# A change to a kernel

A Trainium2 kernel in raw Bass. Each change is traced through the code before it is run; then its result is given, and at the end why.

## The inputs

The reference program's inputs, by name, type and shape:

~~~text
x: float32 [8, 128, 256]
ctx_2048: float32 [8, 128, 256]
L0_xattn_encoding: float32 [2, 1, 1, 256, 8]
L0_xattn_Wq: float32 [128, 128]
L0_xattn_bq: float32 [128]
L0_xattn_Wk: float32 [128, 128]
L0_xattn_bk: float32 [128]
L0_xattn_Wv: float32 [128, 128]
L0_xattn_bv: float32 [128]
L0_xattn_Wm: float32 [128, 128]
L0_xattn_bm: float32 [128]
L0_ffn_gate_w: float32 [64, 256]
L0_ffn_w13: float32 [64, 256, 256]
L0_ffn_w2: float32 [64, 256, 128]
L1_ffn_router_w: float32 [16, 256]
L1_ffn_expert_bias: float32 [16]
L1_ffn_gate_proj: float32 [16, 256, 224]
L1_ffn_up_proj: float32 [16, 256, 224]
L1_ffn_down_proj: float32 [16, 224, 256]
~~~

## The kernel

This version passes the check below. Parts that the changes do not touch are left out, as marked.

~~~python
from contextlib import ExitStack
import numpy as np
import concourse.bass as bass
from concourse import mybir
P = 128
B = 8
D = 256
TOKENS = B * P
# ... lines 9 to 17 stand in the diff
I32 = mybir.dt.int32
U32 = mybir.dt.uint32
ALU = mybir.AluOpType
ACT = mybir.ActivationFunctionType
AX_X = mybir.AxisListType.X
class Layer:
    def __init__(self, name, experts, chosen, inter, unroll):
        self.name, self.experts, self.chosen, self.inter, self.unroll = name, experts, chosen, inter, unroll
        self.chunks = -(-inter // P)
        self.width = inter // self.chunks
        self.lists = TOKENS // P
        self.columns = experts * self.lists
        most = TOKENS * chosen // P + experts - 1
        self.tiles = -(-most // unroll) * unroll
        self.least = TOKENS * chosen // P
        assert self.width * self.chunks == inter and self.tiles <= P
LAYER0 = Layer("l0_", 64, 8, 128, 8)
LAYER1 = Layer("l1_", 16, 4, 224, 6)
class Link:
    def __init__(self, engine, semaphore):
        self.engine, self.semaphore, self.count = engine, semaphore, 0
    def __call__(self, instruction):
        self.count += 1
        instruction.then_inc(self.semaphore, 1)
        self.engine.wait_ge(self.semaphore, self.count)
class Space:
    def __init__(self, nc, stack, prefix):
        self.nc, self.stack, self.prefix = nc, stack, prefix
        self.semaphores = []
        stack.callback(self.clear)
    def sbuf(self, name, shape, dtype):
        return self.stack.enter_context(self.nc.sbuf_tensor(self.prefix + name, shape, dtype))
    def psum(self, name, shape, dtype=F32):
        return self.stack.enter_context(self.nc.psum_tensor(self.prefix + name, shape, dtype))
    def sem(self, name):
        self.semaphores.append(self.nc.alloc_semaphore(self.prefix + name))
        return self.semaphores[-1]
    def clear(self):
        if self.semaphores:
            self.nc.clear_and_free_semaphores(self.semaphores)
            self.nc.all_engine_barrier()
def normalise_stats(nc, link, x, stats, mean_var):
    link(nc.vector.bn_stats(stats[:], x))
    link(nc.vector.bn_aggr(mean_var[:, 0:2], stats[:]))
    link(nc.vector.tensor_scalar(mean_var[:, 1:2], mean_var[:, 1:2], EPS, None, ALU.add))
def reciprocal_root(nc, link, mean_var, work):
    bits, magic = work[:, 0:1].bitcast(I32), float(0x5F3759DF)
    link(nc.vector.tensor_scalar(work[:, 1:2].bitcast(I32), mean_var[:, 1:2].bitcast(I32), 1, None,
                                 ALU.logical_shift_right))
    link(nc.vector.tensor_scalar(bits, work[:, 1:2].bitcast(I32), -1.0, magic, ALU.mult, ALU.add))
    for _ in range(4):
        link(nc.vector.scalar_tensor_tensor(work[:, 1:2], work[:, 0:1], mean_var[:, 1:2], work[:, 0:1],
# ... lines 70 to 76 stand in the diff
        w_turned = s.sbuf("w_turned", [P, 2, P], F32)
        bias = s.sbuf("bias", [P, 7], F32)
        bias_turned = s.sbuf("bias_turned", [P, 2], F32)
        rot = s.sbuf("rot", [P, 2, D], F32)
        x_in = [s.sbuf(f"x_in{n}", [P, D], F32) for n in range(2)]
        c_in = [s.sbuf(f"c_in{n}", [P, D], F32) for n in range(2)]
        x_norm = [s.sbuf(f"x_norm{n}", [P, D], F32) for n in range(2)]
        stats = s.sbuf("stats", [P, 6], F32)
        mean_var = s.sbuf("mean_var", [P, 2], F32)
# ... lines 86 to 89 left out
        rest = [s.sbuf(f"rest{n}", [P, 2, D], F32) for n in range(2)]
        parts = [s.sbuf(f"parts{n}", [P, 2, PARTS, D], BF16) for n in range(2)]
        v_out = [s.sbuf(f"v_out{n}", [P, 2, H, VW], F32) for n in range(2)]
        ps_qk = [s.psum(f"ps_qk{n}", [P, 2, 2, D]) for n in range(2)]
        ps_v = [s.psum(f"ps_v{n}", [P, 2, P]) for n in range(2)]
        consts_loaded, link_v = s.sem("consts_loaded"), s.sem("link_v")
# ... lines 96 to 101 left out
        ones_set, v_kept = s.sem("ones_set"), s.sem("v_kept")
        block = stack.enter_context(nc.Block())
        @block.sync
        def _(sp):
            def load(b):
                if b >= 2:
                    sp.wait_ge(normed, b - 1)
                sp.dma_start(x_in[b % 2][:], x[b]).then_inc(x_loaded[b % 2], 16)
                if b >= 2:
                    sp.wait_ge(projected, b - 1)
                sp.dma_start(c_in[b % 2][:], ctx[b]).then_inc(c_loaded[b % 2], 16)
            sp.dma_start(x_in[0][:], x[0]).then_inc(x_loaded[0], 16)
            sp.dma_start(w[:], weights).then_inc(consts_loaded, 16)
            sp.dma_start(bias[:], biases).then_inc(consts_loaded, 16)
            sp.dma_start(c_in[0][:], ctx[0]).then_inc(c_loaded[0], 16)
            sp.dma_start(rot[:], rotary).then_inc(consts_loaded, 16)
            load(1)
            for b in range(B):
                n = b % 2
                if b + 2 < B:
                    load(b + 2)
                sp.wait_ge(v_kept, b + 1)
                sp.dma_start(values[b], v_out[n][:]).then_inc(stored[n], 16)
                sp.wait_ge(low_cut, b + 1)
                row = 0
                for i in range(PARTS):
                    m = PARTS - i
                    q_to = q_stack[b, row:row + m].rearrange("j p n -> p j n")
                    k_to = k_stack[b, row:row + m].rearrange("j p n -> p j n")
# ... lines 131 to 137 left out
        def _(pe):
# ... lines 139 to 155 left out
        def _(dve):
            link = Link(dve, link_v)
            def normalise(b):
# ... lines 159 to 164 left out
                nc.vector.tensor_scalar(x_norm[n][:], x_in[n][:], mean_var[:, 0:1], root[:, 0:1],
                                        ALU.subtract, ALU.mult).then_inc(normed, 1)
            normalise(0)
            dve.wait_ge(consts_loaded, 48)
            for t in range(2):
                to = w_turned[:, t, :].rearrange("p (j s h) -> p j s h", s=2, h=H)
                of = w[:, t, :].rearrange("p (j s h) -> p j s h", s=2, h=H)
                nc.vector.tensor_scalar(to[:, :, 0, :], of[:, :, 1, :], -1.0, None, ALU.mult)
                last = nc.vector.tensor_copy(to[:, :, 1, :], of[:, :, 0, :])
            last.then_inc(w_ready, 1)
            link(nc.vector.tensor_scalar(bias_turned[:], bias[:, 4:6], bias[:, 6:7], None, ALU.mult))
            for b in range(B):
# ... lines 177 to 181 left out
                    dve.wait_ge(summed, b)
                for t in range(2):
                    nc.vector.scalar_tensor_tensor(straight[:, t, :], ps_qk[n][:, t, 0, :], bias[:, t:t + 1],
                                                   rot[:, 0, :], ALU.add, ALU.mult)
                    last = nc.vector.scalar_tensor_tensor(turned[:, t, :], ps_qk[n][:, t, 1, :],
                                                          bias_turned[:, t:t + 1], rot[:, 1, :], ALU.add, ALU.mult)
                last.then_inc(roped, 1)
        @block.gpsimd
        def _(pool):
# ... lines 191 to 196 stand in the diff
                if b >= 2:
                    pool.wait_ge(low_cut, b - 1)
                nc.gpsimd.tensor_tensor(full[n][:], straight[:], turned[:], ALU.add).then_inc(summed, 1)
                pool.wait_ge(high_cut, b + 1)
                nc.gpsimd.tensor_tensor(rest[n][:], full[n][:], parts[n][:, :, 0, :], ALU.subtract).then_inc(rest_ready, 1)
                pool.wait_ge(mid_cut, b + 1)
# ... lines 203 to 208 stand in the diff
            for b in range(B):
                n = b % 2
# ... lines 211 to 285 stand in the diff
        def _(pool):
            nc.gpsimd.memset(zeros[:], 0.0).then_inc(zeros_set, 1)
            pool.wait_ge(zeros_set, 1)
# ... lines 289 to 410 stand in the diff
        self.rank = s.sbuf(n + "rank", [P, B, E], F32)
        self.index = s.sbuf(n + "index", [P, B, 8], F32)
        self.weight = s.sbuf(n + "weight", [P, B, 8], F32)
        self.before = s.sbuf(n + "before", [P, E], BF16)
        self.first_row = s.sbuf(n + "first_row", [P, E], F32)
class Consts:
    def __init__(self, s):
        self.identity = s.sbuf("identity", [P, P], F32)
        self.earlier = s.sbuf("earlier", [P, P], BF16)
        self.ones = s.sbuf("ones", [P, P], BF16)
        self.ramp = s.sbuf("ramp", [P, P], F32)
        self.number = s.sbuf("number", [P, 1], F32)
        self.token = s.sbuf("token", [P, B], I32)
class Routing:
    def __init__(self, nc, s, layer, kept, consts, gate, gate_bias, table, normed_dram):
        self.nc, self.layer, self.kept, self.consts, self.gate, self.gate_bias = nc, layer, kept, consts, gate, gate_bias
        self.table, self.normed_dram = table, normed_dram
        E = layer.experts
        self.spare = 8 - layer.chosen
        self.stats = s.sbuf("r_stats", [P, 6], F32)
        self.mean_var = s.sbuf("r_mean_var", [P, 2], F32)
        self.root = s.sbuf("r_root", [P, 2], F32)
        self.x_norm = [s.sbuf(f"r_norm{n}", [P, D], F32) for n in range(2)]
        self.x_turned = s.sbuf("r_turned_sb", [P, 2, P], F32)
        self.logits = s.sbuf("r_logits", [P, E], F32)
        self.top = s.sbuf("r_top", [P, 8], F32)
        self.minus_top = s.sbuf("r_minus_top", [P, 1], F32)
        self.expo = s.sbuf("r_expo", [P, E], F32)
        self.total = s.sbuf("r_total", [P, 1], F32)
        self.share = s.sbuf("r_share", [P, 1], F32)
        self.probs = s.sbuf("r_probs", [P, E + self.spare], F32)
        self.taken = s.sbuf("r_taken", [P, E + self.spare], F32)
        self.best = s.sbuf("r_best", [P, 8], F32)
        self.picks = s.sbuf("r_picks", [P, 8], F32)
        self.index = s.sbuf("r_index", [P, 8], U32)
        self.mask = s.sbuf("r_mask", [P, E], BF16)
        self.junk = s.sbuf("r_junk", [P, E], F32)
        self.place = s.sbuf("r_place", [P, 8], F32)
        self.place_int = s.sbuf("r_place_int", [P, 8], I32)
        self.column = s.sbuf("r_column", [P, 8], I32)
        self.address = [s.sbuf(f"r_address{n}", [P, 8], I32) for n in range(2)]
        self.ps_turned = s.psum("r_ps_turned", [P, 2, P])
        self.ps_logits = s.psum("r_ps_logits", [P, E])
        self.ps_rank = s.psum("r_ps_rank", [P, E])
        self.normed = s.sem("r_normed")
        self.stored = [s.sem(f"r_stored{n}") for n in range(2)]
        self.turned = s.sem("r_turned")
        self.turned_kept = s.sem("r_turned_kept")
        self.scored = s.sem("r_scored")
        self.top_known = s.sem("r_top_known")
        self.expo_ready = s.sem("r_expo_ready")
        self.mask_ready = s.sem("r_mask_ready")
        self.ranked = s.sem("r_ranked")
        self.rank_kept = s.sem("r_rank_kept")
        self.places_ready = s.sem("r_places_ready")
        self.scattered = [s.sem(f"r_scattered{n}") for n in range(2)]
    def dve_normalise(self, dve, link, b, x):
# ... lines 468 to 473 left out
        nc.vector.tensor_scalar(self.x_norm[n][:], x, self.mean_var[:, 0:1], self.root[:, 0:1],
                                ALU.subtract, ALU.mult).then_inc(self.normed, 1)
# ... lines 476 to 481 left out
    def pe_turn(self, pe, b):
# ... lines 483 to 485 left out
        for k in range(2):
            last = self.nc.tensor.transpose(self.ps_turned[:, k, :], self.x_norm[b % 2][:, k * P:(k + 1) * P],
                                            self.consts.identity[:])
        last.then_inc(self.turned, 1)
    def act_keep_turned(self, act, b):
# ... lines 491 to 493 left out
        self.nc.scalar.activation(self.x_turned[:], self.ps_turned[:], ACT.Copy).then_inc(self.turned_kept, 1)
# ... lines 495 to 502 left out
    def dve_softmax_top(self, dve, link, b):
        nc = self.nc
        dve.wait_ge(self.scored, b + 1)
        if self.gate_bias is None:
            link(nc.vector.tensor_copy(self.logits[:], self.ps_logits[:]))
        else:
            link(nc.vector.tensor_tensor(self.logits[:], self.ps_logits[:], self.gate_bias[:], ALU.add))
        link(nc.vector.max(self.top[:], self.logits[:]))
        nc.vector.tensor_scalar(self.minus_top[:], self.top[:, 0:1], -1.0, None, ALU.mult).then_inc(self.top_known, 1)
    def act_exponentials(self, act, b):
        act.wait_ge(self.top_known, b + 1)
        self.nc.scalar.activation(self.expo[:], self.logits[:], ACT.Exp, bias=self.minus_top[:, 0:1],
                                  accum_out=self.total[:, 0:1]).then_inc(self.expo_ready, 1)
    def dve_choose(self, dve, link, b):
# ... lines 517 to 523 left out
        link(nc.vector.tensor_scalar(self.probs[:, 0:E], self.expo[:], self.share[:, 0:1], None, ALU.mult))
# ... lines 525 to 532 left out
        if self.spare:
            link(nc.vector.reduce_sum(self.total[:], self.best[:, 0:chosen], AX_X))
            link(nc.vector.reciprocal(self.share[:], self.total[:]))
            link(nc.vector.tensor_scalar(weight[:, b, :], self.best[:], self.share[:, 0:1], None, ALU.mult))
# ... lines 537 to 542 left out
        last = self.nc.tensor.matmul(self.ps_rank[:], self.consts.earlier[:], self.mask[:], start=True, stop=b == 0)
# ... lines 544 to 546 left out
    def dve_places(self, dve, link, b):
# ... lines 548 to 554 left out
        else:
            nc.vector.tensor_tensor(kept.before[:], kept.before[:], self.mask[:], ALU.add).then_inc(self.rank_kept, 1)
        dve.wait_ge(self.rank_kept, 2 * b + 2)
        own_rank(nc, link, self.layer, self.consts.ramp, index, rank, self.junk, self.place)
# ... lines 559 to 566 left out
    def pool_scatter(self, pool, b):
        pool.wait_ge(self.places_ready, b + 1)
        for k in range(self.layer.chosen):
            to = bass.IndirectOffsetOnAxis(ap=self.address[b % 2][:, k:k + 1], axis=0)
# ... lines 571 to 583 left out
def setup_phase(nc, consts, consts_f, token_numbers, tables):
    with ExitStack() as stack:
        s = Space(nc, stack, "su_")
        loaded = s.sbuf("loaded", [P, 3, P], F32)
# ... lines 588 to 591 left out
        def _(sp):
            sp.dma_start(loaded[:], consts_f).then_inc(arrived, 16)
            sp.dma_start(consts.token[:], token_numbers).then_inc(arrived, 16)
            sp.wait_ge(made, 1)
            for layer, table in tables:
                sp.dma_start(table.rearrange("(p c) a -> p (c a)", p=P), zeros[:, 0:layer.columns]).then_inc(zeroed, 16)
            sp.wait_ge(zeroed, 16 * len(tables))
        @block.vector
        def _(dve):
            nc.vector.memset(zeros[:], 0).then_inc(made, 1)
            dve.wait_ge(arrived, 32)
            nc.vector.tensor_copy(consts.identity[:], loaded[:, 0, :]).then_inc(made, 1)
            nc.vector.tensor_copy(consts.earlier[:], loaded[:, 1, :]).then_inc(made, 1)
            nc.vector.tensor_copy(consts.ramp[:], loaded[:, 2, :]).then_inc(made, 1)
            nc.vector.memset(consts.ones[:], 1.0).then_inc(made, 1)
            nc.vector.reduce_sum(consts.number[:], loaded[:, 1, :], AX_X).then_inc(made, 1)
            dve.wait_ge(made, 6)
            nc.vector.tensor_scalar(consts.number[:], consts.number[:], -1.0, float(P - 1), ALU.mult, ALU.add).then_inc(made, 1)
            dve.wait_ge(made, 7)
def merge_phase(nc, consts, kept, x, weights, biases, attended, gate_dram, x_out, table, normed_dram):
    layer = LAYER0
    with ExitStack() as stack:
# ... lines 614 to 627 left out
        weights_loaded, link_v = s.sem("weights_loaded"), s.sem("link_v")
# ... lines 629 to 634 left out
        def _(sp):
            def load(b):
                n = b % 2
                if b >= 2:
                    sp.wait_ge(sums_turned, b - 1)
                sp.dma_start(sums_in[n][:], attended[b]).then_inc(in_loaded[n], 16)
                if b >= 2:
                    sp.wait_ge(x_ready, b - 1)
                sp.dma_start(x_in[n][:], x[b]).then_inc(in_loaded[n], 16)
            load(0)
            sp.dma_start(w[:], weights[:, 3, :]).then_inc(weights_loaded, 16)
            sp.dma_start(bias[:], biases).then_inc(weights_loaded, 16)
# ... lines 647 to 660 left out
        def _(pe):
# ... lines 662 to 690 left out
        def _(act):
# ... lines 692 to 704 left out
        def _(dve):
            link = Link(dve, link_v)
            dve.wait_ge(weights_loaded, 48)
            for b in range(B + 1):
# ... lines 709 to 712 left out
                if b < B:
# ... lines 714 to 719 left out
                    for half in range(2):
                        to = heads[:, half, :].rearrange("p (d g j) -> p g j d", g=4, j=4)
# ... lines 722 to 726 left out
                if b < B:
# ... lines 728 to 731 left out
                    nc.vector.scalar_tensor_tensor(x_new[n][:], ps_merged[:], bias[:, 3:4], x_in[n][:],
                                                   ALU.add, ALU.add).then_inc(x_ready, 1)
# ... lines 734 to 737 left out
        def _(pool):
# ... lines 739 to 741 left out
def tiles_phase(nc, layer, consts, kept, table, normed_dram, up_dram, down_dram, rows_out):
    with ExitStack() as stack:
        s = Space(nc, stack, layer.name)
        E, U, C, W = layer.experts, layer.unroll, layer.chunks, layer.width
# ... lines 746 to 754 left out
        rows = [s.sbuf(f"rows{u}", [P, D], F32) for u in range(U)]
# ... lines 756 to 761 left out
        ps_out = [s.psum(f"ps_out{n}", [P, D]) for n in range(2)]
# ... lines 763 to 765 left out
        column_copied, parted, turned, turned_kept, up_done, silu_done, inner_ready, down_done, out_kept = (
# ... lines 767 to 772 left out
        def apart(engine):
            engine.sem_inc(parted, 1)
        @block.sync
        def _(sp):
            last = groups(sp)
            def load(i, u):
                e = sp.value_load(tile_expert[0:1, bass.ds(i * U + u, 1)], min_val=0, max_val=E - 1)
                sp.dma_start(up_w[u][:], up_dram[bass.ds(e, 1)].rearrange("a p k n -> (a p) k n")).then_inc(weights_loaded[u], 16)
                sp.dma_start(down_w[u][:], down_dram[bass.ds(e, 1)].rearrange("a p k n -> (a p) k n")).then_inc(weights_loaded[u], 16)
# ... lines 782 to 788 left out
        def _(pool):
# ... lines 790 to 804 left out
        def _(pe):
# ... lines 806 to 812 left out
            def step(i, u, first=False):
# ... lines 814 to 822 left out
                for part in range(2):
                    for c in range(C):
                        at = (part * C + c) * W
# ... lines 826 to 837 left out
        def _(act):
            last = groups(act)
            def store(i, u):
                act.wait_ge(out_kept, i * U + u + 1)
                act.dma_start(rows_out[bass.ds(i * U + u, 1)].rearrange("a p n -> (a p) n"), out[u][:]).then_inc(stored[u], 16)
            def step(i, u, first=False):
                t = i * U + u
                act.wait_ge(turned, t + 1)
                nc.scalar.activation(x_turned[u % 2][:], ps_x[u % 2][:], ACT.Copy).then_inc(turned_kept, 1)
# ... lines 847 to 861 left out
        def _(dve):
# ... lines 863 to 865 left out
            def keep(i, u):
                dve.wait_ge(stored[u], i * 16 + 16)
                dve.wait_ge(down_done, i * U + u + 1)
                nc.vector.tensor_copy(out[u][:], ps_out[u % 2][:]).then_inc(out_kept, 1)
            def step(i, u, first=False):
# ... lines 871 to 873 left out
                nc.vector.tensor_tensor(inner[u % 2][:], silu[u % 2][:], ps_up[u % 2][:, 1, :], ALU.mult).then_inc(inner_ready, 1)
# ... lines 875 to 881 left out
def plan_tiles(nc, s, layer, consts, kept, table, lists, lists_loaded, tile_column, tile_expert, last_group_at):
    with ExitStack() as stack:
        s = Space(nc, stack, layer.name + "plan_")
        E, U = layer.experts, layer.unroll
# ... lines 886 to 895 left out
        counted, own_ready, rows_ready, link_v = (s.sem(n) for n in ("counted", "own_ready", "rows_ready", "link_v"))
        block = stack.enter_context(nc.Block())
        @block.sync
        def _(sp):
# ... lines 900 to 902 left out
        def _(pe):
# ... lines 904 to 906 left out
            nc.tensor.transpose(ps_row[0:1, 1, :], expert, consts.identity[:]).then_inc(rows_ready, 1)
        @block.vector
        def _(dve):
# ... lines 910 to 940 left out
class Gather:
    def __init__(self, nc, s, layer, kept, consts, rows_dram):
        self.nc, self.layer, self.kept, self.consts = nc, layer, kept, consts
        self.rows_dram = rows_dram.rearrange("t p n -> (t p) n")
        E = layer.experts
        self.rank = s.sbuf("g_rank", [P, E], F32)
        self.junk = s.sbuf("g_junk", [P, E], F32)
        self.place = s.sbuf("g_place", [P, 8], F32)
        self.row = [s.sbuf(f"g_row{n}", [P, 8], I32) for n in range(2)]
        self.rows = [s.sbuf(f"g_rows{n}", [P, layer.chosen, D], F32) for n in range(2)]
        self.rows_known = s.sem("g_rows_known")
        self.gathered = [s.sem(f"g_gathered{n}") for n in range(2)]
        self.summed = s.sem("g_summed")
    def dve_rows(self, dve, link, b):
# ... lines 955 to 959 left out
        nc.vector.tensor_copy(self.row[n][:], self.place[:]).then_inc(self.rows_known, 1)
# ... lines 961 to 970 left out
        nc, n, last = self.nc, b % 2, self.layer.chosen - 1
# ... lines 972 to 978 left out
def features_phase(nc, consts, kept0, kept1, x, ctx, ctx_turned, rows_dram, gate_dram, gate_bias_dram, x_out, table, normed_dram):
    layer = LAYER1
    scale = 1.0 / float(np.sqrt(D))
    with ExitStack() as stack:
# ... lines 983 to 993 left out
        top = s.sbuf("top", [P, 2], F32)
# ... lines 995 to 1001 left out
        ps_out = s.psum("ps_out", [P, D])
        gather = Gather(nc, s, LAYER0, kept0, consts, rows_dram)
        routing = Routing(nc, s, layer, kept1, consts, gate, gate_bias, table, normed_dram)
        gates_loaded, link_v = s.sem("gates_loaded"), s.sem("link_v")
        in_loaded = [s.sem(f"in_loaded{n}") for n in range(2)]
        x_stored = [s.sem(f"x_stored{n}") for n in range(2)]
        normed, scored, top_known, expo_ready, vals_ready, attended, x_ready = (
            s.sem(n) for n in ("normed", "scored", "top_known", "expo_ready", "vals_ready", "attended", "x_ready"))
        block = stack.enter_context(nc.Block())
        @block.sync
        def _(sp):
            def load(b):
                n = b % 2
                if b >= 2:
                    sp.wait_ge(attended, b - 1)
                sp.dma_start(x_in[n][:], x[b]).then_inc(in_loaded[n], 16)
                sp.dma_start(keys[n][:], ctx[b]).then_inc(in_loaded[n], 16)
                sp.dma_start(vals[n][:], ctx_turned[b]).then_inc(in_loaded[n], 16)
# ... lines 1020 to 1035 left out
        def _(pool):
# ... lines 1037 to 1044 left out
        def _(pe):
            pe.wait_ge(gates_loaded, 32)
            for b in range(B + 1):
# ... lines 1048 to 1059 left out
                if b < B:
# ... lines 1061 to 1063 left out
                    for c in range(2):
                        op = nc.tensor.matmul(ps_out[:], vals_shared[:, c, :], expo[:, c, :], start=c == 0, stop=c == 1)
                    op.then_inc(attended, 1)
# ... lines 1067 to 1069 left out
        def _(act):
            for b in range(B + 1):
                if b >= 1:
                    routing.act_keep_turned(act, b - 1)
                if b < B:
                    act.wait_ge(top_known, b + 1)
                    if b >= 1:
                        act.wait_ge(attended, b)
                    for c in range(2):
                        op = nc.scalar.activation(expo[:, c, :], ps_scores[:, c, :], ACT.Exp, bias=minus_top[:, c:c + 1],
                                                  scale=scale, accum_out=total[:, c:c + 1])
# ... lines 1081 to 1084 left out
        def _(dve):
            link = Link(dve, link_v)
# ... lines 1087 to 1089 left out
            for b in range(B + 1):
                n = b % 2
                if b < B:
# ... lines 1093 to 1101 left out
                    nc.vector.tensor_scalar(x_norm[:], x_sum[n][:], mean_var[:, 0:1], root[:, 0:1],
                                            ALU.subtract, ALU.mult).then_inc(normed, 1)
# ... lines 1104 to 1106 left out
                if b < B:
                    dve.wait_ge(scored, b + 1)
                    link(nc.vector.reduce_max(top[:], ps_scores[:], AX_X))
                    nc.vector.tensor_scalar(minus_top[:], top[:], -scale, None, ALU.mult).then_inc(top_known, 1)
                if b >= 1:
                    routing.dve_softmax_top(dve, link, b - 1)
                if b < B:
                    dve.wait_ge(expo_ready, b + 1)
                    link(nc.vector.reciprocal(share[:], total[:]))
                    for c in range(2):
                        op = nc.vector.tensor_scalar(vals_shared[:, c, :], vals[n][:, c, :], share[:, c:c + 1], None, ALU.mult)
# ... lines 1118 to 1120 left out
                if b < B:
                    dve.wait_ge(attended, b + 1)
                    if b >= 2:
                        dve.wait_ge(x_stored[n], 16 * (b // 2))
                    nc.vector.tensor_tensor(x_new[n][:], x_sum[n][:], ps_out[:], ALU.add).then_inc(x_ready, 1)
# ... lines 1126 to 1129 left out
def last_phase(nc, consts, kept, x, rows_dram, out):
    with ExitStack() as stack:
        s = Space(nc, stack, "ls_")
        x_in = [s.sbuf(f"x_in{n}", [P, D], F32) for n in range(2)]
        x_sum = [s.sbuf(f"x_sum{n}", [P, D], F32) for n in range(2)]
        gather = Gather(nc, s, LAYER1, kept, consts, rows_dram)
        link_v = s.sem("link_v")
        in_loaded = [s.sem(f"in_loaded{n}") for n in range(2)]
        stored = [s.sem(f"stored{n}") for n in range(2)]
        block = stack.enter_context(nc.Block())
        @block.sync
        def _(sp):
# ... lines 1142 to 1152 left out
        def _(pool):
# ... lines 1154 to 1156 left out
        def _(dve):
            link = Link(dve, link_v)
# ... lines 1159 to 1168 left out
def two_layers(nc, x, ctx, ctx_turned, consts_f, token_numbers, weights, biases, rotary, gate0, up0, down0,
# ... lines 1170 to 1172 left out
    q_stack = scratch("q_stack", [B, TERMS, P, D], BF16)
    k_stack = scratch("k_stack", [B, TERMS, P, D], BF16)
    values = scratch("values", [B, P, 2, H, VW])
    attended = scratch("attended", [B, P, 4, D])
    x_mid = [scratch(f"x_mid{n}", [B, P, D]) for n in range(2)]
    normed = [scratch(f"normed{n}", [TOKENS, D]) for n in range(2)]
    tables = [scratch(f"table{n}", [P * layer.columns, 1], I32) for n, layer in enumerate((LAYER0, LAYER1))]
    rows = [scratch(f"rows{n}", [layer.tiles, P, D]) for n, layer in enumerate((LAYER0, LAYER1))]
    with ExitStack() as stack:
# ... lines 1182 to 1190 stand in the diff
                       tables[1], normed[1])
        tiles_phase(nc, LAYER1, consts, kept1, tables[1], normed[1], up1, down1, rows[1])
        last_phase(nc, consts, kept1, x_mid[1], rows[1], out)
def laid_out(x, ctx_2048, L0_xattn_encoding, L0_xattn_Wq, L0_xattn_bq, L0_xattn_Wk, L0_xattn_bk, L0_xattn_Wv,
             L0_xattn_bv, L0_xattn_Wm, L0_xattn_bm, L0_ffn_gate_w, L0_ffn_w13, L0_ffn_w2, L1_ffn_router_w,
             L1_ffn_expert_bias, L1_ffn_gate_proj, L1_ffn_up_proj, L1_ffn_down_proj):
    at = np.arange(P)
    identity = np.eye(P, dtype=np.float32)
    earlier = (at[:, None] < at[None, :]).astype(np.float32)
    ramp = np.broadcast_to(at.astype(np.float32), (P, P))
    sign = np.where(at // H % 2 == 0, -1.0, 1.0).astype(np.float32)
    swap = at ^ H
    bq, bk = L0_xattn_bq, L0_xattn_bk
    rotary = np.repeat(L0_xattn_encoding[:, 0, 0].transpose(2, 0, 1), H, axis=0)
# ... lines 1205 to 1208 left out
    up1 = np.concatenate([L1_ffn_gate_proj, L1_ffn_up_proj], axis=2)
    return {
        "x": x,
        "ctx": ctx_2048,
        "ctx_turned": ctx_2048.transpose(0, 2, 1).reshape(B, 2, P, P).transpose(0, 2, 1, 3),
        "consts_f": np.stack([identity, earlier, ramp], axis=1),
        "token_numbers": (at[:, None] + P * np.arange(B)[None, :]).astype(np.int32),
        "weights": np.stack([w.T for w in (L0_xattn_Wq, L0_xattn_Wk, L0_xattn_Wv, L0_xattn_Wm)], axis=1),
        "biases": np.stack([bq, bk, L0_xattn_bv, L0_xattn_bm, bq[swap], bk[swap], sign], axis=1),
        "rotary": rotary,
        "gate0": gates(L0_ffn_gate_w),
        "up0": by_contraction(L0_ffn_w13.transpose(0, 2, 1)),
        "down0": L0_ffn_w2.transpose(0, 2, 1).reshape(LAYER0.experts, 1, P, D).transpose(0, 2, 1, 3),
        "gate1": gates(L1_ffn_router_w),
        "gate1_bias": np.broadcast_to(L1_ffn_expert_bias, (P, LAYER1.experts)),
        "up1": by_contraction(up1),
        "down1": L1_ffn_down_proj.reshape(LAYER1.experts, LAYER1.chunks, LAYER1.width, D).transpose(0, 2, 1, 3),
    }
def kernel(**inputs):
# ... lines 1228 to 1231 left out
    for name, a in laid_out(**{k: np.asarray(v) for k, v in inputs.items()}).items():
        a = np.ascontiguousarray(a)
# ... lines 1234 to 1239 left out
~~~

## The check

Each version is built for the chip and then run in the instruction-level simulator with its race detector on. The run must end, and the outputs must be finite and agree with the reference within bounds. A version can fail by a data race, a semaphore race, a deadlock, NaN or inf, wrong values, a read of memory that it has not written, or a refusal by the build. The simulator fills memory that was never written with NaN and refuses most reads of bytes that still belong to an earlier tile.

## Change 1, to the kernel above

~~~diff
--- before.py
+++ after.py
@@ -9,9 +9,14 @@
 H = 16
 HD = P // H
 EPS = 1e-5
+WARM_UP = 24
 PARTS = 3
 TERMS = 6
 STACK = TERMS * HD
+TOP = 96
+ROWS = TOP + PARTS
+DEEP = 4
+ONES_PAIR = float(np.array([0x3F803F80], np.uint32).view(np.float32)[0])
 VW = 32
 F32 = mybir.dt.float32
 BF16 = mybir.dt.bfloat16
@@ -70,7 +75,27 @@
                                             ALU.mult, ALU.mult))
         link(nc.vector.tensor_scalar(work[:, 1:2], work[:, 1:2], -0.5, 1.5, ALU.mult, ALU.add))
         link(nc.vector.tensor_tensor(work[:, 0:1], work[:, 0:1], work[:, 1:2], ALU.mult))
-def project_phase(nc, x, ctx, weights, biases, rotary, q_stack, k_stack, values):
+class Operands:
+    def __init__(self, s, q_stack, k_stack, values):
+        self.q_stack, self.k_stack, self.values = q_stack, k_stack, values
+        self.q = [s.sbuf(f"q_in{n}", [ROWS, H * D], BF16) for n in range(DEEP)]
+        self.k = [s.sbuf(f"k_in{n}", [ROWS, H * D], BF16) for n in range(DEEP)]
+        self.v = [s.sbuf(f"v_in{n}", [P, 2, H, VW], F32) for n in range(DEEP)]
+        self.loaded = [s.sem(f"loaded{n}") for n in range(DEEP)]
+        self.rows_set = s.sem("rows_set")
+    def set_rows(self, nc, pool, n):
+        nc.gpsimd.memset(self.k[n][0:TOP].bitcast(F32), 0.0)
+        nc.gpsimd.memset(self.q[n][0:TOP].bitcast(F32), 0.0).then_inc(self.rows_set, 1)
+        pool.wait_ge(self.rows_set, 2 * n + 1)
+        nc.gpsimd.memset(self.k[n][TOP:ROWS].bitcast(F32), ONES_PAIR).then_inc(self.rows_set, 1)
+        pool.wait_ge(self.rows_set, 2 * n + 2)
+    def load(self, engine, b):
+        n = b % DEEP
+        for to, stack in ((self.q, self.q_stack), (self.k, self.k_stack)):
+            engine.dma_start(to[n][0:STACK, :], stack[b].rearrange("t (d h) n -> (t d) (h n)", h=H)).then_inc(self.loaded[n], 16)
+        engine.dma_start(self.v[n][:], self.values[b]).then_inc(self.loaded[n], 16)
+def project_phase(nc, x, ctx, weights, biases, rotary, operands):
+    q_stack, k_stack, values = operands.q_stack, operands.k_stack, operands.values
     with ExitStack() as stack:
         s = Space(nc, stack, "pj_")
         w = s.sbuf("w", [P, 4, P], F32)
@@ -191,6 +216,7 @@
             for n in range(2):
                 last = nc.gpsimd.memset(v_out[n][:], 1.0)
             last.then_inc(ones_set, 1)
+            operands.set_rows(nc, pool, 0)
             for b in range(B):
                 n = b % 2
                 pool.wait_ge(roped, b + 1)
@@ -203,6 +229,8 @@
                 pool.wait_ge(rest_ready, b + 1)
                 nc.gpsimd.tensor_tensor(parts[n][:, :, 2, :], rest[n][:], parts[n][:, :, 1, :],
                                         ALU.subtract).then_inc(low_cut, 1)
+                if 1 <= b < DEEP:
+                    operands.set_rows(nc, pool, b)
         @block.scalar
         def _(act):
             act.wait_ge(ones_set, 1)
@@ -211,75 +239,68 @@
                 act.wait_ge(projected, b + 1)
                 if b >= 2:
                     act.wait_ge(stored[n], 16 * 7 * (b // 2))
+                    if b - 2 < DEEP:
+                        act.wait_ge(operands.rows_set, 2 * (b - 1))
+                        operands.load(act, b - 2)
                 nc.scalar.activation(v_out[n][:, :, :, 0:HD], ps_v[n][:].rearrange("p m (d h) -> p m h d", h=H),
                                      ACT.Copy).then_inc(v_kept, 1)
                 act.wait_ge(summed, b + 1)
                 nc.scalar.activation(parts[n][:, :, 0, :], full[n][:], ACT.Copy).then_inc(high_cut, 1)
                 act.wait_ge(rest_ready, b + 1)
                 nc.scalar.activation(parts[n][:, :, 1, :], rest[n][:], ACT.Copy).then_inc(mid_cut, 1)
-def attend_phase(nc, identity, q_stack, k_stack, values, attended, tails):
-    ROWS = STACK + PARTS
+def attend_phase(nc, identity, operands, attended, tails):
     scale = 1.0 / float(np.sqrt(HD))
     HALF = H // 2
+    HALVES = 2 * B
+    LEAD = H + 4
+    q_in, k_in, v_in, loaded = operands.q, operands.k, operands.v, operands.loaded
     with ExitStack() as stack:
         s = Space(nc, stack, "at_")
-        DEEP = 3
-        q_in = [s.sbuf(f"q_in{n}", [ROWS, H * D], BF16) for n in range(DEEP)]
-        k_in = [s.sbuf(f"k_in{n}", [ROWS, H * D], BF16) for n in range(DEEP)]
-        v_in = [s.sbuf(f"v_in{n}", [P, 2, H, VW], F32) for n in range(DEEP)]
         top = s.sbuf("top", [P, 2 * H], F32)
         top_rest = s.sbuf("top_rest", [P, 2, 2 * HALF], F32)
         top_parts = s.sbuf("top_parts", [P, 2, PARTS, 2 * HALF], F32)
         top_cut = s.sbuf("top_cut", [P, 2 * HALF], BF16)
         top_rows = [s.sbuf(f"top_rows{n}", [PARTS * 2 * HALF, P], BF16) for n in range(2)]
-        RING = 8
+        RING, TOPS, SCORES = 12, 2, 3
         prob = [s.sbuf(f"prob{n}", [P, 2, D], F32) for n in range(RING)]
         out = [s.sbuf(f"out{n}", [P, 4, D], F32) for n in range(2)]
-        ps_top = [s.psum(f"ps_top{n}", [P, 2, D]) for n in range(2)]
-        ps_score = [s.psum(f"ps_score{n}", [P, 2, D]) for n in range(3)]
+        ps_top = [s.psum(f"ps_top{n}", [P, 2, D]) for n in range(TOPS)]
+        ps_score = [s.psum(f"ps_score{n}", [P, 2, D]) for n in range(SCORES)]
         ps_out = [s.psum(f"ps_out{n}", [P, 2, D]) for n in range(2)]
         ps_rows = s.psum("ps_rows", [P, P])
         zeros = s.sbuf("zeros", [P, D], F32)
-        zeros_set, tails_zeroed = s.sem("zeros_set"), s.sem("tails_zeroed")
-        loaded = [s.sem(f"loaded{n}") for n in range(DEEP)]
-        ones_set, top_scored, top_found, parts_cut, rows_turned, rows_kept = (
-            s.sem(n) for n in ("ones_set", "top_scored", "top_found", "parts_cut", "rows_turned", "rows_kept"))
+        zeros_set, tails_zeroed, link_g = s.sem("zeros_set"), s.sem("tails_zeroed"), s.sem("link_g")
+        top_scored, top_found, parts_cut, rows_turned, rows_kept = (
+            s.sem(n) for n in ("top_scored", "top_found", "parts_cut", "rows_turned", "rows_kept"))
         rows_placed = [s.sem(f"rows_placed{n}") for n in range(2)]
         scored, prob_ready, weighted, out_kept, link_v = (
             s.sem(n) for n in ("scored", "prob_ready", "weighted", "out_kept", "link_v"))
         stored = [s.sem(f"stored{n}") for n in range(2)]
         block = stack.enter_context(nc.Block())
-        def head_columns(h, half=None):
-            return slice(h * D, (h + 1) * D) if half is None else slice(h * D + half * P, h * D + (half + 1) * P)
+        def columns(at, half=None):
+            first = at % H * D + (half or 0) * P
+            return slice(first, first + (D if half is None else P))
         @block.sync
         def _(sp):
-            def load(b):
-                n = b % DEEP
-                if b >= DEEP:
-                    sp.wait_ge(weighted, 4 * (b - DEEP + 1))
-                sp.dma_start(q_in[n][0:STACK, :], q_stack[b].rearrange("t (d h) n -> (t d) (h n)", h=H)).then_inc(loaded[n], 16)
-                sp.dma_start(k_in[n][0:STACK, :], k_stack[b].rearrange("t (d h) n -> (t d) (h n)", h=H)).then_inc(loaded[n], 16)
-                sp.dma_start(v_in[n][:], values[b]).then_inc(loaded[n], 16)
-            def place(b, half):
-                n = b % DEEP
-                sp.wait_ge(rows_kept, 2 * b + half + 1)
+            def place(hh):
+                b, half = hh // 2, hh % 2
+                sp.wait_ge(rows_kept, hh + 1)
                 for i in range(PARTS):
-                    to = q_in[n][STACK + i:STACK + i + 1, half * HALF * D:(half + 1) * HALF * D]
+                    to = q_in[b % DEEP][TOP + i:TOP + i + 1, half * HALF * D:(half + 1) * HALF * D]
                     sp.dma_start(to.rearrange("a (r n) -> a r n", n=P),
                                  top_rows[half][i * 2 * HALF:(i + 1) * 2 * HALF, :]).then_inc(rows_placed[half], 16)
-            sp.wait_ge(ones_set, 1)
-            for b in range(DEEP):
-                load(b)
-            place(0, 0)
-            place(0, 1)
+            for hh in range(3):
+                place(hh)
             for b in range(B):
-                if b + 1 < B:
-                    place(b + 1, 0)
-                    place(b + 1, 1)
+                if 2 * b + 3 < HALVES:
+                    place(2 * b + 3)
                 if b + DEEP < B:
-                    load(b + DEEP)
+                    sp.wait_ge(weighted, 4 * (b + 1))
+                    operands.load(sp, b + DEEP)
                 sp.wait_ge(out_kept, 2 * b + 2)
                 sp.dma_start(attended[b], out[b % 2][:]).then_inc(stored[b % 2], 16)
+                if 2 * b + 4 < HALVES:
+                    place(2 * b + 4)
             for n in range(2):
                 sp.wait_ge(stored[n], 16 * (B // 2))
         @block.gpsimd
@@ -289,122 +310,110 @@
             for tail in tails:
                 pool.dma_start(tail.rearrange("t p n -> p t n"),
                                zeros[:].unsqueeze(1).broadcast_to([P, tail.shape[0], D])).then_inc(tails_zeroed, 16)
+            link = Link(pool, link_g)
+            for hh in range(HALVES):
+                half = hh % 2
+                pool.wait_ge(top_found, (hh + 1) * HALF)
+                if hh >= 2:
+                    pool.wait_ge(rows_turned, hh - 1)
+                tops = top[:, half * 2 * HALF:(half + 1) * 2 * HALF]
+                part, rest = top_parts[:, half], top_rest[:, half]
+                link(nc.gpsimd.tensor_scalar(top_cut[:], tops, -1.0, None, ALU.mult))
+                link(nc.gpsimd.tensor_copy(part[:, 0, :], top_cut[:]))
+                link(nc.gpsimd.tensor_tensor(rest, tops, part[:, 0, :], ALU.add))
+                link(nc.gpsimd.tensor_scalar(top_cut[:], rest, -1.0, None, ALU.mult))
+                link(nc.gpsimd.tensor_copy(part[:, 1, :], top_cut[:]))
+                link(nc.gpsimd.tensor_tensor(rest, rest, part[:, 1, :], ALU.add))
+                nc.gpsimd.tensor_scalar(part[:, 2, :], rest, -1.0, None, ALU.mult).then_inc(parts_cut, 1)
             pool.wait_ge(tails_zeroed, 16 * len(tails))
         @block.tensor
         def _(pe):
-            def score_for_top(b, h):
-                n, at = b % DEEP, b * H + h
-                if h == 0:
-                    pe.wait_ge(loaded[n], 48 * (b // DEEP + 1))
-                if at >= 2:
-                    pe.wait_ge(top_found, at - 1)
+            def score_for_top(at):
+                n = at // H % DEEP
+                if at % H == 0:
+                    pe.wait_ge(loaded[n], 48 * (at // H // DEEP + 1))
+                if at >= TOPS:
+                    pe.wait_ge(top_found, at - TOPS + 1)
                 for half in range(2):
-                    last = nc.tensor.matmul(ps_top[at % 2][:, half, :], q_in[n][0:STACK, head_columns(h, half)],
-                                            k_in[n][0:STACK, head_columns(h)], start=True, stop=True)
+                    last = nc.tensor.matmul(ps_top[at % TOPS][:, half, :], q_in[n][0:TOP, columns(at, half)],
+                                            k_in[n][0:TOP, columns(at)], start=True, stop=True)
                 last.then_inc(top_scored, 1)
-            def turn_tops(b, half):
-                at = 2 * b + half
-                pe.wait_ge(parts_cut, at + 1)
-                if at >= 1:
-                    pe.wait_ge(rows_kept, at)
-                nc.tensor.transpose(ps_rows[0:PARTS * 2 * HALF, :], top_parts[:, half].rearrange("p i c -> p (i c)"),
+            def turn_tops(hh):
+                pe.wait_ge(parts_cut, hh + 1)
+                if hh >= 1:
+                    pe.wait_ge(rows_kept, hh)
+                nc.tensor.transpose(ps_rows[0:PARTS * 2 * HALF, :], top_parts[:, hh % 2].rearrange("p i c -> p (i c)"),
                                     identity[:]).then_inc(rows_turned, 1)
-            def score(b, h):
-                n, at = b % DEEP, b * H + h
-                if h % HALF == 0:
-                    pe.wait_ge(rows_placed[h // HALF], 16 * PARTS * (b + 1))
-                if at >= 3:
-                    pe.wait_ge(prob_ready, at - 2)
+            def score(at):
+                n = at // H % DEEP
+                if at % HALF == 0:
+                    pe.wait_ge(rows_placed[at // HALF % 2], 16 * PARTS * (at // H + 1))
+                if at >= SCORES:
+                    pe.wait_ge(prob_ready, at - SCORES + 1)
                 for half in range(2):
-                    last = nc.tensor.matmul(ps_score[at % 3][:, half, :], k_in[n][0:ROWS, head_columns(h, half)],
-                                            q_in[n][0:ROWS, head_columns(h)], start=True, stop=True)
+                    last = nc.tensor.matmul(ps_score[at % SCORES][:, half, :], k_in[n][0:ROWS, columns(at, half)],
+                                            q_in[n][0:ROWS, columns(at)], start=True, stop=True)
                 last.then_inc(scored, 1)
-            def weigh(b, g):
-                n = b % DEEP
-                pe.wait_ge(prob_ready, b * H + 4 * g + 4)
-                if b >= 1 and g % 2 == 0:
-                    pe.wait_ge(out_kept, 2 * (b - 1) + g // 2 + 1)
-                for half in range(2):
-                    for j in range(4):
-                        h = 4 * g + j
-                        last = nc.tensor.matmul(ps_out[g // 2][32 * j:32 * j + VW, g % 2, :], v_in[n][:, half, h, :],
-                                                prob[(b * H + h) % RING][:, half, :], start=half == 0, stop=half == 1,
-                                                skip_group_check=True)
-                last.then_inc(weighted, 1)
-            pe.wait_ge(ones_set, 1)
-            for h in range(H):
-                score_for_top(0, h)
-                if h == HALF + 1:
-                    turn_tops(0, 0)
-            turn_tops(0, 1)
-            for b in range(B):
-                for h in range(H):
-                    score(b, h)
-                    if b + 1 < B:
-                        score_for_top(b + 1, h)
-                    if h == 2 and b >= 1:
-                        weigh(b - 1, 3)
-                    if h in (5, 9, 13):
-                        weigh(b, (h - 5) // 4)
-                    if h == HALF + 2 and b + 1 < B:
-                        turn_tops(b + 1, 0)
-                if b + 1 < B:
-                    turn_tops(b + 1, 1)
-            weigh(B - 1, 3)
+            def weigh(group, half):
+                b, g = group // 4, group % 4
+                if half == 0:
+                    pe.wait_ge(prob_ready, 4 * group + 4)
+                    if b >= 1 and g % 2 == 0:
+                        pe.wait_ge(out_kept, 2 * (b - 1) + g // 2 + 1)
+                for j in range(4):
+                    last = nc.tensor.matmul(ps_out[g // 2][32 * j:32 * j + VW, g % 2, :], v_in[b % DEEP][:, half, 4 * g + j, :],
+                                            prob[(4 * group + j) % RING][:, half, :], start=half == 0, stop=half == 1,
+                                            skip_group_check=True)
+                if half == 1:
+                    last.then_inc(weighted, 1)
+            for at in range(-LEAD, B * H + 4):
+                if 0 <= at < B * H:
+                    score(at)
+                if at + LEAD < B * H:
+                    score_for_top(at + LEAD)
+                if at >= 4 and at % 4 == 1:
+                    weigh(at // 4 - 1, 0)
+                if at >= 4 and at % 4 == 3:
+                    weigh(at // 4 - 1, 1)
+                hh, late = divmod(at + LEAD - 4, HALF)
+                if late == HALF - 1 and hh < HALVES:
+                    turn_tops(hh)
+                if at == -1:
+                    for _ in range(WARM_UP):
+                        nc.tensor.matmul(ps_score[0][:, 0, :], k_in[0][0:TOP, 0:P], k_in[0][0:TOP, 0:D], start=True, stop=True)
         @block.vector
         def _(dve):
-            link = Link(dve, link_v)
-            for n in range(DEEP):
-                last = nc.vector.memset(k_in[n][:], 1.0)
-            last.then_inc(ones_set, 1)
-            for b in range(B):
-                for h in range(H):
-                    at = b * H + h
-                    dve.wait_ge(top_scored, at + 1)
-                    nc.vector.reduce_max(top[:, 2 * h:2 * h + 2], ps_top[at % 2][:], AX_X).then_inc(top_found, 1)
-                    if h % HALF == HALF - 1:
-                        half = h // HALF
-                        dve.wait_ge(top_found, at + 1)
-                        if b >= 1:
-                            dve.wait_ge(rows_turned, 2 * b + half - 1)
-                        tops = top[:, half * 2 * HALF:(half + 1) * 2 * HALF]
-                        part, rest = top_parts[:, half], top_rest[:, half]
-                        link(nc.vector.tensor_scalar(top_cut[:], tops, -1.0, None, ALU.mult))
-                        link(nc.vector.tensor_copy(part[:, 0, :], top_cut[:]))
-                        link(nc.vector.scalar_tensor_tensor(rest, tops, -1.0, part[:, 0, :], ALU.mult, ALU.subtract))
-                        link(nc.vector.tensor_copy(top_cut[:], rest))
-                        link(nc.vector.tensor_copy(part[:, 1, :], top_cut[:]))
-                        nc.vector.tensor_tensor(part[:, 2, :], rest, part[:, 1, :], ALU.subtract).then_inc(parts_cut, 1)
+            for at in range(B * H):
+                dve.wait_ge(top_scored, at + 1)
+                if at >= H and at % HALF == 0:
+                    dve.wait_ge(parts_cut, at // HALF - 1)
+                h = at % H
+                nc.vector.reduce_max(top[:, 2 * h:2 * h + 2], ps_top[at % TOPS][:], AX_X).then_inc(top_found, 1)
         @block.scalar
         def _(act):
-            def keep_rows(b, half):
-                act.wait_ge(rows_turned, 2 * b + half + 1)
-                if b >= 1:
-                    act.wait_ge(rows_placed[half], 16 * PARTS * b)
-                nc.scalar.activation(top_rows[half][:], ps_rows[0:PARTS * 2 * HALF, :], ACT.Copy).then_inc(rows_kept, 1)
-            def keep_out(b, pair):
-                act.wait_ge(weighted, 4 * b + 2 * pair + 2)
+            def keep_rows(hh):
+                act.wait_ge(rows_turned, hh + 1)
+                if hh >= 2:
+                    act.wait_ge(rows_placed[hh % 2], 16 * PARTS * (hh // 2))
+                nc.scalar.activation(top_rows[hh % 2][:], ps_rows[0:PARTS * 2 * HALF, :], ACT.Copy).then_inc(rows_kept, 1)
+            def keep_out(pair):
+                b = pair // 2
+                act.wait_ge(weighted, 2 * pair + 2)
                 if b >= 2:
                     act.wait_ge(stored[b % 2], 16 * (b // 2))
-                nc.scalar.activation(out[b % 2][:, 2 * pair:2 * pair + 2, :], ps_out[pair][:], ACT.Copy).then_inc(out_kept, 1)
-            keep_rows(0, 0)
-            keep_rows(0, 1)
-            for b in range(B):
-                for h in range(H):
-                    at = b * H + h
+                nc.scalar.activation(out[b % 2][:, 2 * (pair % 2):2 * (pair % 2) + 2, :], ps_out[pair % 2][:],
+                                     ACT.Copy).then_inc(out_kept, 1)
+            for at in range(-LEAD, B * H + 5):
+                if 0 <= at < B * H:
                     act.wait_ge(scored, at + 1)
                     if at >= RING:
                         act.wait_ge(weighted, (at - RING) // 4 + 1)
-                    nc.scalar.activation(prob[at % RING][:], ps_score[at % 3][:], ACT.Exp, scale=scale).then_inc(prob_ready, 1)
-                    if h == 4 and b >= 1:
-                        keep_out(b - 1, 1)
-                    if h == 11:
-                        keep_out(b, 0)
-                    if h == HALF + 3 and b + 1 < B:
-                        keep_rows(b + 1, 0)
-                if b + 1 < B:
-                    keep_rows(b + 1, 1)
-            keep_out(B - 1, 1)
+                    nc.scalar.activation(prob[at % RING][:], ps_score[at % SCORES][:], ACT.Exp, scale=scale).then_inc(prob_ready, 1)
+                hh, late = divmod(at + LEAD - 5, HALF)
+                if late == HALF - 1 and hh < HALVES:
+                    keep_rows(hh)
+                if at >= HALF + 4 and at % HALF == 4:
+                    keep_out(at // HALF - 1)
 class Kept:
     def __init__(self, s, layer):
         E, n = layer.experts, layer.name
@@ -1182,9 +1191,11 @@
         s = Space(nc, stack, "")
         consts, kept0, kept1 = Consts(s), Kept(s, LAYER0), Kept(s, LAYER1)
         setup_phase(nc, consts, consts_f, token_numbers, [(LAYER0, tables[0]), (LAYER1, tables[1])])
-        project_phase(nc, x, ctx, weights, biases, rotary, q_stack, k_stack, values)
-        attend_phase(nc, consts.identity, q_stack, k_stack, values, attended,
-                     [to[layer.least:] for layer, to in zip((LAYER0, LAYER1), rows)])
+        with ExitStack() as attention:
+            operands = Operands(Space(nc, attention, "op_"), q_stack, k_stack, values)
+            project_phase(nc, x, ctx, weights, biases, rotary, operands)
+            attend_phase(nc, consts.identity, operands, attended,
+                         [to[layer.least:] for layer, to in zip((LAYER0, LAYER1), rows)])
         merge_phase(nc, consts, kept0, x, weights, biases, attended, gate0, x_mid[0], tables[0], normed[0])
         tiles_phase(nc, LAYER0, consts, kept0, tables[0], normed[0], up0, down0, rows[0])
         features_phase(nc, consts, kept0, kept1, x_mid[0], ctx, ctx_turned, rows[0], gate1, gate1_bias, x_mid[1],
~~~

### Trace

1. The diff, hunk by hunk.
 - Constants: `TOP = 96`, `ROWS = 99`, `DEEP = 4`, `WARM_UP = 24`, `ONES_PAIR`.
 - `Operands`: q, k and v slots, `loaded[0..3]` and `rows_set`, used in both the project and attend phases.
 - Project, pool: `set_rows` for slot 0 before the loop and for slots 1 to 3 after `low_cut`.
 - Project, act: `operands.load(act, b - 2)` for b = 2..5.
 - Attend, setup: ring of 12; PSUM banks 2 + 3 + 2 + 1; `link_g` new, `ones_set` gone.
 - Attend, sp: `place(hh)` and loads from batch 4 on.
 - Attend, pool: takes over the cutting of the tops.
 - Attend, PE: one loop `range(-LEAD, B * H + 4)`, split `weigh`, warm-up matmuls.
 - Attend, DVE and act: new loops, with `keep_rows` and `keep_out` placed by index.
 - `two_layers`: an outer stack owns the operands.

2. Space. Each q or k slot takes 16 * 256 * 2 = 8192 bytes per partition and each v slot 4096, so four slots take 81920. `prob` takes 12 * 2048 = 24576. With `out` and the project buffers this stays far below the usable size. PSUM in attend is 8 tiles of at most one bank each, 8 banks, as before.

3. Row setting. Do all rows have a writer? `memset(self.k[n][0:TOP]...)` and the same for q zero rows 0..95; k rows 96..98 get 0x3F803F80 words, which are pairs of bf16 1.0. The start partitions are 0 and 96. The k memset has no increment of its own, but the q memset after it has one. Each Q7 core works through its share in order, and completion needs all eight cores, so that increment covers both. q rows 96..98 are written by `place`. Closed.

4. Loads in project. At b = 2 act waits `stored[0] >= 112`, that is 7 stores of 16 (values plus 2 * 3), and `rows_set >= 2`. At b = 5 it waits `stored[1] >= 224` and `rows_set >= 8`; slot 3 is set at the end of pool's b = 3. Batch b's stores need `v_kept` b+1, so none of them can fill the count early. The DRAM data has landed before it is read. Closed.

5. Reloading a slot. `sp.wait_ge(weighted, 4 * (b + 1))` precedes `load(sp, b + 4)`. For b = 0 that means groups 0..3 are done, and with them all reads of slot 0. PE's wait for batch 4 is `loaded[0] >= 96`. Closed.

6. Pool's cutting. part0 = bf16(-top), rest = top + part0, part1 = bf16(-rest), rest += part1, part2 = -rest: the parts sum to -top. Every dependent pair goes through `link`. No operand is in PSUM. DVE at 16 waits `parts_cut >= 1` before it overwrites half 0 of `top`. Closed, provided that `rows_turned` counts real turns.

7. Weighing. Group g runs half 0 at 4g + 5 and half 1 at 4g + 7, the last at 129 and 131, inside a range that ends at 131. Groups in one bank do not interleave, so a later `start=True` clears bits only after the earlier group has finished. By the Trainium skill's PSUM page, that flag clears bits and not data. `prob` 12 waits `weighted >= 1`, raised at PE's 7. Closed.

8. Warm-up. At -1 the matmuls write `ps_score[0]` and read loaded rows of `k_in[0]`. `score(0)` follows on PE, and act reads only after `scored >= 1`. Closed.

9. The turn schedule. When does `hh, late = divmod(at + LEAD - 4, HALF)` fire on PE? The loop starts at -20:
 - at -20: divmod(-4, 8) = (-1, 4), no.
 - at -17: divmod(-1, 8) = (-1, 7). `late == HALF - 1` holds, and `hh < HALVES` holds for -1.
 - at -9: (0, 7), the intended first turn.
 - at 7: (2, 7); at 111: (15, 7), the last.
 Nothing demands hh >= 0, so `turn_tops(-1)` is emitted. It waits `parts_cut >= 0`, which is always met, and transposes `top_parts[:, -1 % 2]`, half 1. That half is first written by pool for hh = 1, after `top_found >= 16`. At PE's -17 only `score_for_top(0..3)` have been issued. The transpose therefore reads SBUF that this tensor has never had written, and increments `rows_turned` one time too many.

10. The same on act. `divmod(at + LEAD - 5, HALF)` at -16 is divmod(-1, 8) = (-1, 7), so `keep_rows(-1)` is emitted. No earlier trip issues anything: scoring needs at >= 0 and `keep_out` needs at >= 12. It is thus act's first instruction of the phase. It waits `rows_turned >= 0`, already met, and copies `ps_rows[0:48, :]` into `top_rows[1]`. PE's first turn comes only after `loaded[0]`, four scorings and at least `top_found >= 2`. Act is not held back, so `ps_rows` is read before any write to it in this phase. That read and PE's transpose are also unordered.

11. What follows. The stray copy makes `rows_kept` 1. SP's `place(0)` waits `rows_kept >= 1`, passes, and its DMAs read `top_rows[0]`. The stray copy wrote `top_rows[1]`; `top_rows[0]` is first written by `keep_rows(0)` at act's -8. That act copy now waits `rows_turned >= 1`, which the stray transpose meets. So q rows 96..98 would receive unwritten bytes, every later turn count would be early by one, and further races follow on `ps_rows` and `top_rows`.

12. Remaining places. With hh >= 0 the sp order holds: `place(2b + 3)` is ready at act's 16b + 16 and needed at 16b + 24; `place(2b + 4)` is ready at 16b + 24 and needed at 16b + 32. `keep_out(15)` is at 132, inside act's range. No deadlock shows; the extra increments only make waits weaker.

13. Weighing up. The negative floor division emits one turn and one keep for half -1 on every schedule. Met first is act's copy out of `ps_rows` before anything has been written there, followed by the DMA from unwritten `top_rows[0]` and the transpose of unwritten `top_parts`. The data race on `ps_rows` comes with its second access, and NaN in the scores would be the later consequence. The forecast is a read of memory never written, with a race or a NaN report as the nearest alternatives.

Verdict before the run: it reads memory that it has not written, or goes out of bounds (chance of passing: 3 in 100).

### Result

The version read memory that it had not written, or went out of bounds.

~~~text
RuntimeError: Attempt to read data for psum tensor at_ps_rows (id: 12) accessed memory that's uninitialized
~~~

## Trying a fix

Steps 9 and 10 found this fault. The tensor at_ps_rows in the message is ps_rows, read by act's keep_rows(-1), since divmod(-1, 8) is (-1, 7) and only hh < HALVES is tested. The guards before turn_tops and keep_rows both need the lower bound 0.

~~~diff
--- before.py
+++ after.py
@@ -377,5 +377,5 @@
                     weigh(at // 4 - 1, 1)
                 hh, late = divmod(at + LEAD - 4, HALF)
-                if late == HALF - 1 and hh < HALVES:
+                if late == HALF - 1 and 0 <= hh < HALVES:
                     turn_tops(hh)
                 if at == -1:
@@ -411,5 +411,5 @@
                     nc.scalar.activation(prob[at % RING][:], ps_score[at % SCORES][:], ACT.Exp, scale=scale).then_inc(prob_ready, 1)
                 hh, late = divmod(at + LEAD - 5, HALF)
-                if late == HALF - 1 and hh < HALVES:
+                if late == HALF - 1 and 0 <= hh < HALVES:
                     keep_rows(hh)
                 if at >= HALF + 4 and at % HALF == 4:
~~~

With both bounds, the turns and keeps run for hh 0 to 15 only, so rows_turned and rows_kept count real work and the first read of ps_rows follows its transpose. No space or semaphore is added. The remaining risk is a second fault that the early stop hid: an ordering in the new shared operands, in the warm-up matmuls on ps_score[0], or in the pool's cutting. The counts traced for these hold, so a pass is likely. Chance of passing: 82 in 100.

The patched version passed the check.

The pass confirms that the lower bound 0 on both guards removes the read of `ps_rows` and that no fault hidden behind it stops the check; the patched version was not run on a chip. The patch cures the fault: the surplus transpose and copy are no longer emitted, and no order is added. It gives up nothing of the change. The run tested both hunks together, so it does not prove either alone.

## Why change 1 failed

In Python floor division by `HALF`, which is 8, the dividends `at + LEAD - 4` and `at + LEAD - 5` give quotient -1 for values from -8 to -1, and -1 gives remainder 7, so an upper bound alone admits half -1. Before the change the halves were named outright, by `turn_tops(0, 0)`-like calls from loops over `b` and `h` that started at 0, so no negative half could arise.

A chip would be harmed (not run). The surplus `rows_kept` lets `place(0)` send `top_rows[0]` before it is filled. The surplus `rows_turned` lets `keep_rows(0)` copy before the real turn. The code settles both. PE and act may also meet in that bank, which the Trainium skill's PSUM page calls a hardware error.

The trace in hindsight. The forecast made before the first run was right. Step 10 decided it, with the copy at act's trip -16; step 9 found the twin on PE at -17, and step 11 the surplus counts. Step 8 is loose in one word: the warm-up reads rows 0..95 of `k_in[0]`, of which only rows 0..47 are loaded, while rows 48..95 hold the zeros of `set_rows`; its conclusion stands, since act waits for `rows_set` before it issues the load. The trip numbers recount correctly: real turns at -9 to 111, `keep_rows(0)` at -8, `keep_out(15)` at 132. Step 2's comparison with the limit includes project buffers that are partly left out, and step 4's seven stores rest partly on left-out lines, supported by the printed `16 * 7`. The pass of the patched version supports steps 3 to 8 and 12 under the simulator only.

To carry over. When a loop is moved to start at a negative index and work is placed by `divmod`, evaluate the quotient and remainder on the negative trips: floor division can satisfy the remainder test with a negative quotient, and an upper bound alone then emits extra work whose waits of zero never hold it.
